# A change to a kernel

A Trainium2 kernel in raw Bass. Each change is traced through the code before it is run; then its result is given, and at the end why.

## The inputs

The reference program's inputs, by name, type and shape:

~~~text
L0_attn_x: float32 [8, 1024, 128]
L0_attn_Wq: float32 [128, 1024]
L0_attn_Wk: float32 [128, 1024]
L0_attn_Wv: float32 [128, 1024]
L0_attn_Wb: float32 [128, 8]
L0_attn_Wa: float32 [128, 8]
L0_attn_A_log: float32 [8]
L0_attn_dt_bias: float32 [8]
L0_attn_Wg: float32 [128, 1024]
L0_attn_o_norm_w: float32 [128]
L0_attn_Wo: float32 [1024, 128]
L0_attn_W_fc: float32 [128, 512]
L0_attn_W_proj: float32 [512, 128]
L0_ffn_gate_w: float32 [8, 128]
L0_ffn_expert_w: float32 [8, 128, 128]
L0_ffn_expert_b: float32 [8, 128]
L0_ffn_combine_w: float32 [128, 128]
~~~

## The kernel

This version passes the check below. Parts that the changes do not touch are left out, as marked.

~~~python
from contextlib import ExitStack
import concourse.bass as bass
from concourse import mybir
ALU = mybir.AluOpType
ACT = mybir.ActivationFunctionType
AX = mybir.AxisListType
F32 = mybir.dt.float32
F16 = mybir.dt.float16
P = 128
H = 8
HD = H * P
BANK = 512
HH = H // 2
GRP = 4
BLK = 16
ESC = 1024.0
LN_EPS, RMS_EPS = 1e-5, 1e-6
# ... lines 18 to 25 left out
def wait(eng, sem, value):
    if not isinstance(value, int) or value > 0:
        eng.wait_ge(sem, value)
def delta_moe(nc, x, Wq, Wk, Wv, Wb, Wa, A_log, dt_bias, Wg, o_norm_w, Wo, W_fc, W_proj,
              gate_w, expert_w, expert_b, combine_w, out, dram):
    B, S_LEN, D = x.shape
    T = B * S_LEN // P
    CH = S_LEN // P
    NG = T // GRP
    DFF = W_fc.shape[1]
    NF = DFF // P
    NE = gate_w.shape[0]
# ... lines 38 to 40 left out
    out_t = out.rearrange("b s d -> (b s) d")
    y_d, hT_d, xp_d, al_d, ce_d, x1_d, tT_d = (dram[k] for k in ("y", "hT", "xp", "al", "ce", "x1", "tT"))
    with ExitStack() as ctx:
        def sb(name, shape, dt=F32):
            return ctx.enter_context(nc.sbuf_tensor(name, shape, dt))
        sems = {}
        def sem(name):
            if name not in sems:
                sems[name] = nc.alloc_semaphore(name=name)
            return sems[name]
# ... lines 51 to 54 left out
        bank = [ctx.enter_context(nc.psum_tensor(f"bank{i}", [P, BANK], F32)) for i in range(8)]
        ident = sb("ident", [P, P])
# ... lines 57 to 59 left out
        mhalf = sb("mhalf", [P, 64])
# ... lines 61 to 68 left out
        W_ARENA = 28 * HD
        arena = sb("arena", [P, W_ARENA])
        with ExitStack() as c1:
# ... lines 72 to 93 left out
            def _(sp):
# ... lines 95 to 120 left out
            def _(pool):
# ... lines 122 to 178 left out
            def _(dve):
                v = nc.vector
                cnt = [0]
                def link(ins):
                    cnt[0] += 1
                    ins.then_inc(sem("v1"), 1)
                    dve.wait_ge(sem("v1"), cnt[0])
# ... lines 186 to 263 left out
            def _(act):
# ... lines 265 to 267 left out
                def z_group(g, k):
# ... lines 269 to 274 left out
                    a.copy(z[:, bass.ds(g * GRP, GRP), :].rearrange("p t k -> p (t k)"),
                           bank[4 + k][:, 0:GRP * 2 * H]).then_inc(sem("z_ready"), 1)
# ... lines 277 to 289 left out
            def _(pe):
# ... lines 291 to 318 left out
        with ExitStack() as c2:
# ... lines 320 to 347 left out
            hT = c2.enter_context(nc.sbuf_tensor("hT", [P, 2, P], F32))
# ... lines 349 to 362 left out
            hh = lambda a, f: a[:, f * BANK:(f + 1) * BANK]
# ... lines 364 to 395 left out
            def _(sp):
# ... lines 397 to 400 left out
                def body(tau, p):
                    a, c = tau + 1, tau - 1
                    if isinstance(tau, int) and tau == -1:
                        load_h(0, 0)
                    if live("a", tau):
                        wait(sp, sem("scan"), a)
                        sp.dma_start(alb[:], al_d[bass.ds(a * H, H)].rearrange("(o h) i -> o (h i)", o=1)
                                     .broadcast_to([P, HD])).then_inc(sem("al_in"), 16)
                        if not isinstance(tau, int) or a + 1 < T:
                            load_h(a + 1, p)
                    if live("c", tau):
                        wait(sp, sem("xp_ready"), c)
                        wait(sp, made("GT"), at("GT", c - 1, 1))
                        sp.dma_start(hTc[:], hT_d[bass.ds(c, 1)].rearrange("a p i -> p (a i)")).then_inc(sem("hTc_in"), 16)
                        sp.dma_start(yt[:], y_d[bass.ds(c, 1)].rearrange("a p i -> p (a i)")).then_inc(sem("y_in"), 16)
                        sp.wait_ge(sem("xp_ready"), c + 1)
                        sp.dma_start(xp_d[bass.ds(c, 1)].rearrange("a p i -> p (a i)"), xpt[:]).then_inc(sem("xp_out"), 16)
# ... lines 418 to 424 left out
                sp.wait_ge(sem("xp_out"), 16 * T)
            @bB.tensor
            def _(pe):
                mm = nc.tensor.matmul
                def heads(name, tau, f, t, lhs, rhs):
                    claim(pe, name, tau, f)
                    for j in range(HH):
                        h = f * HH + j
                        ins = mm(ps(name, f)[:, j * P:j * P + P], lhs(h), rhs(h), start=(j == 0), stop=(j == HH - 1),
                                 skip_group_check=True)
# ... lines 435 to 437 left out
                def project(name, tau, f, w, lhs):
                    claim(pe, name, tau, f)
                    mm(ps(name, f), lhs, hh(w, f), start=True, stop=True).then_inc(made(name), 1)
# ... lines 441 to 454 left out
                def body(tau, p):
# ... lines 456 to 475 left out
                    for n in range(BLK - 1):
                        if Bs:
# ... lines 478 to 482 left out
                            mm(SUB[:, 0:P], ident16[:], identp8[:].rearrange("p h c -> p (h c)"), start=True, stop=False,
                               skip_group_check=True)
                            for h in range(H):
                                rhs = identp[:] if n == 0 else Tp[:, h, :]
                                ins = mm(SUB[:, h * BLK:(h + 1) * BLK], col(Nbd)(h), rhs, start=False, stop=(h == H - 1),
                                         skip_group_check=True)
# ... lines 489 to 494 left out
                        elif C and n < 4:
                            pe.wait_ge(read("D"), at("D", c, f))
# ... lines 497 to 516 left out
                    for lv in range(3):
                        if Bs:
                            for f in range(2):
                                if lv == 0:
                                    pe.wait_ge(sem("Nhi"), upto(b, f))
                                else:
                                    pe.wait_ge(read(f"T{lv - 1}"), at(f"T{lv - 1}", b, f))
# ... lines 524 to 535 left out
                        if Bs:
                            for f in range(2):
                                pe.wait_ge(read(f"X{lv}"), at(f"X{lv}", b, f))
# ... lines 539 to 542 left out
                    if Bs:
                        pe.wait_ge(sem("Nlo"), b + 1)
                        for f in range(2):
# ... lines 546 to 549 left out
                            mm(o, ident16[:], ident4[:].rearrange("p h c -> p (h c)"), start=False, stop=False,
                               skip_group_check=True)
# ... lines 552 to 571 left out
            def _(act):
                a_ = nc.scalar
                def body(tau, p):
# ... lines 575 to 577 left out
                    def take(name, t, f, dst, func=ACT.Copy, scale=1.0):
                        act.wait_ge(made(name), at(name, t, f))
                        a_.activation(hh(dst, f), ps(name, f), func, scale=scale).then_inc(read(name), 1)
                    if Bs:
                        for f in range(2):
# ... lines 583 to 585 left out
                            a_.copy(hh(Nhi, f), hh(N32, f)).then_inc(sem("Nhi"), 1)
# ... lines 587 to 591 left out
                    for n in range(BLK - 1):
                        if Bs:
                            act.wait_ge(sem("sub_made"), (BLK - 1) * b + n + 1)
                            a_.copy(Tp[:].rearrange("p h c -> p (h c)"), SUB[:, 0:P]).then_inc(sem("sub"), 1)
# ... lines 596 to 639 left out
            def _(dve):
                v = nc.vector
                def body(tau, p):
# ... lines 643 to 648 left out
                    if Bs:
                        for f in range(2):
                            dve.wait_ge(made("G"), at("G", b, f))
                            dve.wait_ge(sem("Ebn"), b + 1)
                            v.tensor_tensor(hh(N32, f), ps("G", f), hh(N32, f), ALU.mult).then_inc(read("G"), 1)
                        for f in range(2):
                            dve.wait_ge(made("QK"), at("QK", b, f))
                            wait(dve, made("PD"), at("PD", b - 2, f))
                            v.tensor_tensor(hh(Pm[p], f), ps("QK", f), hh(Eb, f), ALU.mult).then_inc(read("QK"), 1)
                    if C:
                        wait(dve, read("SU"), at("SU", c - 1, 1))
                        v.tensor_copy(cur[:], tab[:, bass.ds(c, 1), :].rearrange("p a k -> p (a k)")).then_inc(sem("cur"), 1)
                        dve.wait_ge(sem("cur"), c + 1)
                        for f in range(2):
                            dve.wait_ge(made("KS"), at("KS", c, f))
                            wait(dve, made("D"), at("D", c - 1, f))
# ... lines 665 to 671 left out
                    for n in range(BLK - 1):
                        f = n % 2
                        if A and n == 2:
                            dve.wait_ge(sem("ksq"), a + 1)
                            wait(dve, sem("rk"), a)
                            v.tensor_reduce(ksum[:], hv(sq), AX.X, ALU.add).then_inc(sem("ksum"), 1)
# ... lines 678 to 693 left out
                        elif A and n == 10:
# ... lines 695 to 699 left out
                            v.tensor_tensor_scan(Eb, alb[:], bI[:], 0.0, ALU.mult, ALU.add).then_inc(sem("scan"), 1)
                        elif C and n == 12:
                            dve.wait_ge(sem("osq"), c + 1)
                            v.tensor_reduce(osum[:], hv(osq), AX.X, ALU.add).then_inc(sem("osum"), 1)
                        elif A and n == 13:
                            dve.wait_ge(sem("qsq"), a + 1)
                            v.tensor_reduce(qsum[:], hv(sq), AX.X, ALU.add).then_inc(sem("qsum"), 1)
                            dve.wait_ge(sem("qsum"), a + 1)
                            v.tensor_scalar(ssq[:, bass.ds(a, 1), :].rearrange("p a h -> p (a h)"), qsum[:], RMS_EPS, None,
                                            ALU.add).then_inc(sem("ssq_ready"), 1)
                    if Bs:
                        dve.wait_ge(sem("sub"), (BLK - 1) * (b + 1))
                        wait(dve, made("E"), at("E", b - 1, 1))
                        v.tensor_tensor(Tm.rearrange("p (h g c) -> p h g c", h=H, c=BLK),
                                        Tp[:].rearrange("p h (a c) -> p h a c", a=1).broadcast_to([P, H, P // BLK, BLK]),
                                        maskbd[:].rearrange("p (a g c) -> p a g c", a=1, c=BLK).broadcast_to([P, H, P // BLK, BLK]),
                                        ALU.mult).then_inc(sem("Tbd"), 1)
                    for lv in range(3):
                        if Bs:
                            for f in range(2):
                                dve.wait_ge(made(f"X{lv}"), at(f"X{lv}", b, f))
# ... lines 721 to 724 left out
                                v.tensor_tensor(h4(hh(Xm, f)), h4(ps(f"X{lv}", f)), bcm(mask[lv]), ALU.mult
                                                ).then_inc(read(f"X{lv}"), 1)
# ... lines 727 to 730 left out
                    if C:
# ... lines 732 to 734 left out
                        v.tensor_tensor(xpt[:], AUX[:, 0:P], yt[:], ALU.add).then_inc(sem("xp_ready"), 1)
                    if Bs:
                        for f in range(2):
                            dve.wait_ge(made("C"), at("C", b, f))
                            wait(dve, made("D"), at("D", b - 1, f))
                            v.scalar_tensor_tensor(hh(UF, f), ps("C", f), 1.0 / ESC, hh(Um, f), ALU.mult, ALU.add
# ... lines 741 to 743 left out
            def _(pool):
                g = nc.gpsimd
                bch = lambda cols: cols.rearrange("p (h a) -> p h a", a=1).broadcast_to([P, H, P])
                def body(tau, p):
# ... lines 748 to 750 left out
                    if Bs:
                        pool.wait_ge(sem("Nhi"), upto(b, 1))
                        wait(pool, sem("sub_made"), (BLK - 1) * b)
                        g.tensor_tensor(hv(Nbd), hv(Nhi), maskbd[:].rearrange("p (a c) -> p a c", a=1).broadcast_to([P, H, P]),
                                        ALU.mult).then_inc(sem("Nbd"), 1)
                        g.tensor_tensor(Nlo, N32, Nhi, ALU.subtract).then_inc(sem("Nlo"), 1)
                    if A:
# ... lines 758 to 762 left out
                        g.tensor_tensor(hv(bI[:]), ident[:].rearrange("p (a c) -> p a c", a=1).broadcast_to([P, H, P]),
                                        bch(tab[:, bass.ds(a, 1), 0:H].rearrange("p a h -> p (a h)")), ALU.mult
                                        ).then_inc(sem("bI"), 1)
                        pool.wait_ge(sem("ksum"), a + 1)
                        g.tensor_tensor(ksum[:], ksum[:], keps[:], ALU.add).then_inc(sem("kpe"), 1)
                        pool.wait_ge(sem("kpe"), a + 1)
                        g.tensor_tensor(rk[:], ksum[:], mhalf[:, 0:H], ALU.pow).then_inc(sem("rk"), 1)
# ... lines 770 to 776 left out
                    if A:
# ... lines 778 to 781 left out
                        g.tensor_tensor(N32, bI[:], Eb, ALU.subtract).then_inc(sem("Ebn"), 1)
                        wait(pool, made("SU"), at("SU", a - 2, 1))
                        pool.wait_ge(sem("kh"), a + 1)
                        g.tensor_tensor(hv(kw[q]), hv(kbuf), hv(Eb)[:, :, P - 1:P].broadcast_to([P, H, P]), ALU.mult
                                        ).then_inc(sem("kw"), 1)
                    if C:
# ... lines 788 to 792 left out
                        step(g.tensor_tensor(o[:, 0, :], ssq[:, bass.ds(c, 1), :].rearrange("p a h -> p (a h)"),
                                             mhalf[:, 0:H], ALU.pow), 1)
# ... lines 795 to 797 left out
                        pool.wait_ge(sem("osum"), c + 1)
                        step(g.tensor_tensor(o[:, 3, :], o[:, 2, :], osum[:], ALU.mult), 4)
                        step(g.tensor_tensor(o[:, 3, :], o[:, 3, :], keps[:], ALU.add), 5)
                        step(g.tensor_tensor(o[:, 4, :], o[:, 3, :], mhalf[:, 0:H], ALU.pow), 6)
                        g.tensor_tensor(o[:, 4, :], o[:, 4, :], o[:, 1, :], ALU.mult).then_inc(sem("r"), 1)
                        pool.wait_ge(sem("r"), c + 1)
                        pool.wait_ge(read("GT"), at("GT", c, 1))
# ... lines 805 to 820 stand in the diff
            gwT = cutt(NE)
            sm = cutt(12 * GRP).rearrange("p (k t) -> p k t", k=12)
# ... lines 823 to 837 stand in the diff
                sp.dma_start(wfc, W_fc).then_inc(sem("m_w"), 16)
# ... lines 839 to 930 stand in the diff
                pe.wait_ge(sem("m_w"), 48)
# ... lines 932 to 1002 stand in the diff
                pool.wait_ge(sem("e_wt"), 1)
# ... lines 1004 to 1015 stand in the diff
                cnt = [0]
                def link(ins):
# ... lines 1018 to 1023 stand in the diff
                link(v.tensor_reduce(red, c8(pr), AX.X, ALU.add))
                link(v.reciprocal(red, red))
                link(v.tensor_tensor(c8(pr), c8(pr), bce(red), ALU.mult))
                dve.wait_ge(sem("e_io"), 1)
                link(v.tensor_copy(wt, pr))
                for oh in (oh1, oh2):
                    link(v.tensor_reduce(red, c8(wt), AX.X, ALU.max))
                    link(v.tensor_tensor(c8(sc), c8(wt), bce(red), ALU.is_equal))
                    link(v.tensor_tensor(sc, sc, io, ALU.mult))
                    link(v.tensor_reduce(red, c8(sc), AX.X, ALU.max))
                    link(v.tensor_tensor(c8(oh), c8(sc), bce(red), ALU.is_equal))
# ... lines 1035 to 1058 stand in the diff
                act.wait_ge(sem("e_sh"), 1)
                a_.activation(pr, pr, ACT.Exp).then_inc(sem("e_ex"), 1)
                for f in range(2):
                    act.wait_ge(sem("e_wp"), f + 1)
# ... lines 1063 to 1081 stand in the diff
            def _(pe):
                mm = nc.tensor.matmul
                pe.wait_ge(sem("e_w"), 48)
                for f in range(2):
                    for j in range(HE):
                        e = f * HE + j
                        ins = nc.tensor.transpose(bank[f][:, j * P:j * P + P], ews[:, e * P:e * P + P], ident[:])
# ... lines 1089 to 1115 stand in the diff
        "L0_ffn_gate_w", "L0_ffn_expert_w", "L0_ffn_expert_b", "L0_ffn_combine_w"]
def kernel(**inputs):
    import numpy as _np
    import concourse.bacc as _bacc
    from concourse.bass_utils import run_bass_kernel_spmd as _run
    nc = _bacc.Bacc("TRN2", target_bir_lowering=False, num_devices=1)
    arrays, args = {}, []
    for name in _INS:
# ... lines 1124 to 1129 left out
    dram = {k: nc.dram_tensor(f"scratch_{k}", s, F32, kind="Internal").ap() for k, s in (
# ... lines 1131 to 1135 left out
~~~

## The check

Each version is built for the chip and then run in the instruction-level simulator with its race detector on. The run must end, and the outputs must be finite and agree with the reference within bounds. A version can fail by a data race, a semaphore race, a deadlock, NaN or inf, wrong values, a read of memory that it has not written, or a refusal by the build. The simulator fills memory that was never written with NaN and refuses most reads of bytes that still belong to an earlier tile. The race detector takes semaphore waits and drains, with what follows from them, as order. Queue order serves between TensorE's matmuls and transposes, except in the row-tile case below; on another engine it does not order a compute instruction's write after an earlier compute instruction's read, whatever the distance. It also counts as data races, when nothing orders them, two engines on one PSUM bank and 32-partition quadrant, reads included; two matmuls from different row tiles of one tiling mode into one bank and quadrant; and two Pool instructions in which different Q7 cores both read or both write the same 16 partitions, the cores being counted from each operand's start partition. A wait on an engine's compute instruction covers its earlier compute instructions. Most reads of SBUF or PSUM bytes last written under another tensor's name are refused, padding included.

## Change 1, to the kernel above

~~~diff
--- before.py
+++ after.py
@@ -805,16 +805,32 @@
                         g.tensor_tensor(hv(osq), hv(gbuf), bch(o[:, 4, :]), ALU.mult).then_inc(sem("sgr"), 1)
                 run(pool, body)
         end_program()
+        def groups(eng, body, lag):
+            first = lag + 2 - lag % 2
+            last = NG - 2 + NG % 2
+            for g in range(first):
+                body(g, g % 2)
+            with eng.Fori(first, last - 1, 2) as g0:
+                body(g0, 0)
+                body(g0 + 1, 1)
+            for g in range(last, NG + lag):
+                body(g, g % 2)
+        def within(g):
+            return not isinstance(g, int) or 0 <= g < NG
+        GW = GRP * P
+        t4 = lambda a: a.rearrange("p (t d) -> p t d", t=GRP)
+        gsl = lambda d, g: d[bass.ds(g * GRP, GRP)].rearrange("t p d -> p t d")
         with ExitStack() as c3:
             off3 = [0]
             def cutt(n):
                 off3[0] += n
                 assert off3[0] <= W_ARENA
                 return arena[:, off3[0] - n:off3[0]]
-            GW = GRP * P
-            two = lambda: [cutt(GW) for _ in range(2)]
-            xg, xpg = two(), two()
-            sqg, mg, mTg, x1g, tg, tTg = cutt(GW), cutt(GW), cutt(GW), two(), cutt(GW), two()
+            xg = [cutt(GW) for _ in range(2)]
+            xpg = [cutt(GW) for _ in range(2)]
+            xsg = [cutt(GW) for _ in range(2)]
+            sqg, mg, mTg, tg, x1g = (cutt(GW) for _ in range(5))
+            tTg = [cutt(GW) for _ in range(2)]
             h1, h2 = cutt(NF * GW), cutt(NF * GW)
             wfc = cutt(DFF)
             wpj = cutt(NF * P).rearrange("p (j n) -> p j n", j=NF)
@@ -823,15 +839,7 @@
             st3 = cutt(GRP * 6).rearrange("p (t s) -> p t s", s=6)
             gws = cutt(P)
             lg = cutt(T * NE).rearrange("p (t e) -> p t e", e=NE)
-            t4 = lambda a: a.rearrange("p (t d) -> p t d", t=GRP)
             bcd = lambda a: a.rearrange("p (t a) -> p t a", a=1).broadcast_to([P, GRP, P])
-            gsl = lambda d, g: d[bass.ds(g * GRP, GRP)].rearrange("t p d -> p t d")
-            def groups(eng, body):
-                for g in range(2):
-                    body(g, g)
-                with eng.Fori(2, NG - 1, 2) as g0:
-                    body(g0, 0)
-                    body(g0 + 1, 1)
             b3 = c3.enter_context(nc.Block())
             @b3.sync
             def _(sp):
@@ -839,92 +847,108 @@
                 sp.dma_start(wpj, W_proj.rearrange("(j p) n -> p j n", p=P)).then_inc(sem("m_w"), 16)
                 sp.dma_start(gws[0:NE, :], gate_w).then_inc(sem("m_w"), 16)
                 def body(g, k):
-                    wait(sp, sem("m_x1"), g - 1)
+                    wait(sp, sem("xs_sum"), g - 1)
+                    wait(sp, sem("m_m"), g - 1)
                     sp.dma_start(t4(xg[k]), x_t[bass.ds(g * GW, GW), :].rearrange("(t p) d -> p t d", p=P)
                                  ).then_inc(sem(f"m_in{k}"), 16)
                     sp.dma_start(t4(xpg[k]), gsl(xp_d, g)).then_inc(sem(f"m_in{k}"), 16)
-                groups(sp, body)
+                groups(sp, body, 0)
             @b3.gpsimd
             def _(pool):
                 g_ = nc.gpsimd
                 def body(g, k):
-                    pool.wait_ge(sem(f"m_in{k}"), 16 * (g - k) + 32)
-                    g_.tensor_tensor(sqg, xpg[k], xpg[k], ALU.mult).then_inc(sem("m_sq"), 1)
-                    pool.wait_ge(sem("m_ms"), g + 1)
-                    g_.tensor_tensor(sm[:, 1, :], sm[:, 0, :], mhalf[:, 0:GRP], ALU.pow).then_inc(sem("m_r"), 1)
-                    for j in range(NF):
-                        pool.wait_ge(sem("m_relu"), NF * g + j + 1)
-                        if j == 0:
-                            wait(pool, sem("m_pj"), g)
-                        g_.tensor_tensor(h2[:, j * GW:(j + 1) * GW], h1[:, j * GW:(j + 1) * GW],
-                                         h1[:, j * GW:(j + 1) * GW], ALU.mult).then_inc(sem("m_h2"), 1)
-                    pool.wait_ge(sem("m_var"), g + 1)
-                    g_.tensor_tensor(sm[:, 6, :], sm[:, 5, :], mhalf[:, 0:GRP], ALU.pow).then_inc(sem("m_r3"), 1)
-                groups(pool, body)
+                    if within(g):
+                        pool.wait_ge(sem(f"m_in{k}"), 16 * (g - k) + 32)
+                        wait(pool, sem("m_ssum"), g)
+                        g_.tensor_tensor(sqg, xpg[k], xpg[k], ALU.mult).then_inc(sem("m_sq"), 1)
+                        pool.wait_ge(sem("m_ms"), g + 1)
+                        g_.tensor_tensor(sm[:, 1, :], sm[:, 0, :], mhalf[:, 0:GRP], ALU.pow).then_inc(sem("m_r"), 1)
+                    if within(g - 1):
+                        for j in range(NF):
+                            pool.wait_ge(sem("m_relu"), NF * (g - 1) + j + 1)
+                            if j == 0:
+                                wait(pool, sem("m_pj"), g - 1)
+                            g_.tensor_tensor(h2[:, j * GW:(j + 1) * GW], h1[:, j * GW:(j + 1) * GW],
+                                             h1[:, j * GW:(j + 1) * GW], ALU.mult).then_inc(sem("m_h2"), 1)
+                    if within(g - 2):
+                        pool.wait_ge(sem("m_var"), g - 1)
+                        g_.tensor_tensor(sm[:, 6, :], sm[:, 5, :], mhalf[:, 0:GRP], ALU.pow).then_inc(sem("m_r3"), 1)
+                groups(pool, body, 2)
             @b3.vector
             def _(dve):
                 v = nc.vector
-                NL = 8
                 def body(g, k):
-                    def link(ins, i):
-                        ins.then_inc(sem("m_v"), 1)
-                        dve.wait_ge(sem("m_v"), NL * g + i)
-                    dve.wait_ge(sem("m_sq"), g + 1)
-                    link(v.tensor_reduce(sm[:, 0, :], t4(sqg), AX.X, ALU.add), 1)
-                    v.tensor_scalar(sm[:, 0, :], sm[:, 0, :], 1.0 / D, RMS_EPS, ALU.mult, ALU.add).then_inc(sem("m_ms"), 1)
-                    dve.wait_ge(sem("m_r"), g + 1)
-                    wait(dve, sem("m_mTp"), g)
-                    v.tensor_tensor(t4(mg), t4(xpg[k]), bcd(sm[:, 1, :]), ALU.mult).then_inc(sem("m_m"), 1)
-                    dve.wait_ge(sem("m_in0" if k == 0 else "m_in1"), 16 * (g - k) + 32)
-                    wait(dve, sem(f"x1_out{k}"), 8 * (g - k))
-                    link(v.tensor_tensor(x1g[k], xg[k], xpg[k], ALU.add), 2)
-                    dve.wait_ge(sem("m_pj"), g + 1)
-                    v.tensor_tensor(x1g[k], x1g[k], bank[6][:, :], ALU.add).then_inc(sem("m_x1"), 1)
-                    dve.wait_ge(sem("m_x1"), g + 1)
-                    for j in range(GRP):
-                        ins = v.bn_stats(st3[:, j, :], x1g[k][:, j * P:j * P + P])
-                    link(ins, 3)
-                    v.tensor_tensor(sm[:, 2, :], st3[:, :, 1], st3[:, :, 4], ALU.add)
-                    v.tensor_tensor(sm[:, 4, :], st3[:, :, 2], st3[:, :, 5], ALU.add)
-                    link(v.tensor_tensor(sm[:, 3, :], st3[:, :, 1], st3[:, :, 4], ALU.subtract), 4)
-                    v.tensor_scalar(sm[:, 7, :], sm[:, 2, :], 0.5, None, ALU.mult)
-                    link(v.scalar_tensor_tensor(sm[:, 3, :], sm[:, 3, :], 0.25, sm[:, 3, :], ALU.mult, ALU.mult), 5)
-                    link(v.scalar_tensor_tensor(sm[:, 5, :], sm[:, 4, :], 1.0 / D, sm[:, 3, :], ALU.mult, ALU.add), 6)
-                    v.tensor_scalar(sm[:, 5, :], sm[:, 5, :], LN_EPS, None, ALU.add).then_inc(sem("m_var"), 1)
-                    wait(dve, sem("m_tTp"), g)
-                    link(v.tensor_tensor(t4(tg), t4(x1g[k]), bcd(sm[:, 7, :]), ALU.subtract), 7)
-                    dve.wait_ge(sem("m_r3"), g + 1)
-                    link(v.tensor_tensor(t4(tg), t4(tg), bcd(sm[:, 6, :]), ALU.mult), 8)
-                    v.memset(sm[:, 8, :], 0.0).then_inc(sem("m_t"), 1)
-                    dve.wait_ge(sem("m_lgp"), g + 1)
-                    v.tensor_copy(lg[:, bass.ds(g * GRP, GRP), :].rearrange("p t e -> p (t e)"),
-                                  bank[7][:, 0:GRP * NE]).then_inc(sem("m_lg"), 1)
-                groups(dve, body)
+                    if within(g):
+                        dve.wait_ge(sem("m_sq"), g + 1)
+                        wait(dve, sem("m_r"), g)
+                        v.tensor_reduce(sm[:, 0, :], t4(sqg), AX.X, ALU.add).then_inc(sem("m_ssum"), 1)
+                        dve.wait_ge(sem("m_ssum"), g + 1)
+                        v.tensor_scalar(sm[:, 0, :], sm[:, 0, :], 1.0 / D, RMS_EPS, ALU.mult, ALU.add).then_inc(sem("m_ms"), 1)
+                    if within(g - 2):
+                        c = g - 2
+                        def link(ins, i):
+                            ins.then_inc(sem("m_v"), 1)
+                            dve.wait_ge(sem("m_v"), 6 * c + i)
+                        dve.wait_ge(sem("m_pj"), c + 1)
+                        wait(dve, sem("x1_out"), 16 * c)
+                        dve.wait_ge(sem("xs_sum"), c + 1)
+                        v.tensor_tensor(x1g, xsg[k], bank[6][:, :], ALU.add).then_inc(sem("m_x1"), 1)
+                        dve.wait_ge(sem("m_x1"), c + 1)
+                        for j in range(GRP):
+                            ins = v.bn_stats(st3[:, j, :], x1g[:, j * P:j * P + P])
+                        link(ins, 1)
+                        v.tensor_tensor(sm[:, 2, :], st3[:, :, 1], st3[:, :, 4], ALU.add)
+                        v.tensor_tensor(sm[:, 4, :], st3[:, :, 2], st3[:, :, 5], ALU.add)
+                        link(v.tensor_tensor(sm[:, 3, :], st3[:, :, 1], st3[:, :, 4], ALU.subtract), 2)
+                        v.tensor_scalar(sm[:, 7, :], sm[:, 2, :], 0.5, None, ALU.mult)
+                        link(v.scalar_tensor_tensor(sm[:, 3, :], sm[:, 3, :], 0.25, sm[:, 3, :], ALU.mult, ALU.mult), 3)
+                        link(v.scalar_tensor_tensor(sm[:, 5, :], sm[:, 4, :], 1.0 / D, sm[:, 3, :], ALU.mult, ALU.add), 4)
+                        v.tensor_scalar(sm[:, 5, :], sm[:, 5, :], LN_EPS, None, ALU.add).then_inc(sem("m_var"), 1)
+                        wait(dve, sem("m_tTp"), c)
+                        link(v.tensor_tensor(t4(tg), t4(x1g), bcd(sm[:, 7, :]), ALU.subtract), 5)
+                        dve.wait_ge(sem("m_r3"), c + 1)
+                        v.tensor_tensor(t4(tg), t4(tg), bcd(sm[:, 6, :]), ALU.mult).then_inc(sem("m_t"), 1)
+                    if within(g):
+                        dve.wait_ge(sem("m_r"), g + 1)
+                        wait(dve, sem("m_mTp"), g)
+                        v.tensor_tensor(t4(mg), t4(xpg[k]), bcd(sm[:, 1, :]), ALU.mult).then_inc(sem("m_m"), 1)
+                        dve.wait_ge(sem(f"m_in{k}"), 16 * (g - k) + 32)
+                        v.tensor_tensor(xsg[k], xg[k], xpg[k], ALU.add).then_inc(sem("xs_sum"), 1)
+                    if within(g - 3):
+                        dve.wait_ge(sem("m_lgp"), g - 2)
+                        v.tensor_copy(lg[:, bass.ds((g - 3) * GRP, GRP), :].rearrange("p t e -> p (t e)"),
+                                      bank[7][:, 0:GRP * NE]).then_inc(sem("m_lg"), 1)
+                groups(dve, body, 3)
             @b3.scalar
             def _(act):
                 a_ = nc.scalar
                 act.wait_ge(sem("m_gwp"), 1)
                 a_.copy(gwT, bank[7][:, 0:NE]).then_inc(sem("m_gwT"), 1)
                 def body(g, k):
-                    act.wait_ge(sem("m_mTp"), g + 1)
-                    wait(act, sem("m_fc"), NF * g)
-                    a_.copy(mTg, bank[0][:, :]).then_inc(sem("m_mT"), 1)
-                    for j in range(NF):
-                        act.wait_ge(sem("m_fc"), NF * g + j + 1)
-                        if j == 0:
-                            wait(act, sem("m_h2"), NF * g)
-                        a_.activation(h1[:, j * GW:(j + 1) * GW], bank[1 + j][:, :], ACT.Relu).then_inc(sem("m_relu"), 1)
-                    act.wait_ge(sem("m_x1"), g + 1)
-                    act.dma_start(gsl(x1_d, g), t4(x1g[k])).then_inc(sem(f"x1_out{k}"), 16)
-                    act.wait_ge(sem("m_tTp"), g + 1)
-                    wait(act, sem(f"tT_out{k}"), 8 * (g - k))
-                    wait(act, sem("m_lgp"), g - 1)
-                    a_.copy(tTg[k], bank[5][:, :]).then_inc(sem("m_tT"), 1)
-                    act.wait_ge(sem("m_tT"), g + 1)
-                    act.dma_start(gsl(tT_d, g), t4(tTg[k])).then_inc(sem(f"tT_out{k}"), 16)
-                groups(act, body)
-                for n in ("x1_out0", "x1_out1", "tT_out0", "tT_out1"):
-                    act.wait_ge(sem(n), 8 * NG)
+                    if within(g - 1):
+                        for j in range(NF):
+                            act.wait_ge(sem("m_fc"), NF * (g - 1) + j + 1)
+                            if j == 0:
+                                wait(act, sem("m_h2"), NF * (g - 1))
+                            a_.activation(h1[:, j * GW:(j + 1) * GW], bank[1 + j][:, :], ACT.Relu).then_inc(sem("m_relu"), 1)
+                    if within(g - 2):
+                        act.wait_ge(sem("m_x1"), g - 1)
+                        act.dma_start(gsl(x1_d, g - 2), t4(x1g)).then_inc(sem("x1_out"), 16)
+                    if within(g):
+                        act.wait_ge(sem("m_mTp"), g + 1)
+                        wait(act, sem("m_fc"), NF * g)
+                        a_.copy(mTg, bank[0][:, :]).then_inc(sem("m_mT"), 1)
+                    if within(g - 3):
+                        c, kc = g - 3, 1 - k
+                        act.wait_ge(sem("m_tTp"), c + 1)
+                        wait(act, sem(f"tT_out{kc}"), 8 * (c - kc))
+                        wait(act, sem("m_lgp"), c - 1)
+                        a_.copy(tTg[kc], bank[5][:, :]).then_inc(sem("m_tT"), 1)
+                        act.wait_ge(sem("m_tT"), c + 1)
+                        act.dma_start(gsl(tT_d, c), t4(tTg[kc])).then_inc(sem(f"tT_out{kc}"), 16)
+                groups(act, body, 3)
+                for n, v in (("x1_out", 16 * NG), ("tT_out0", 8 * NG), ("tT_out1", 8 * NG)):
+                    act.wait_ge(sem(n), v)
             @b3.tensor
             def _(pe):
                 mm = nc.tensor.matmul
@@ -932,71 +956,85 @@
                 nc.tensor.transpose(bank[7][:, 0:NE], gws[0:NE, :], ident[0:NE, 0:NE]).then_inc(sem("m_gwp"), 1)
                 pe.wait_ge(sem("m_gwT"), 1)
                 def body(g, k):
-                    pe.wait_ge(sem("m_m"), g + 1)
-                    for j in range(GRP):
-                        ins = nc.tensor.transpose(bank[0][:, j * P:j * P + P], mg[:, j * P:j * P + P], ident[:])
-                    ins.then_inc(sem("m_mTp"), 1)
-                    pe.wait_ge(sem("m_mT"), g + 1)
-                    for j in range(NF):
-                        wait(pe, sem("m_relu"), NF * g - NF + j + 1)
-                        mm(bank[1 + j][:, :], wfc[:, j * P:j * P + P], mTg, start=True, stop=True).then_inc(sem("m_fc"), 1)
-                    pe.wait_ge(sem("m_h2"), NF * g + NF)
-                    for t in range(GRP):
+                    if within(g - 1):
+                        pe.wait_ge(sem("m_mT"), g)
                         for j in range(NF):
-                            ins = mm(bank[6][:, t * P:t * P + P], h2[:, j * GW + t * P:j * GW + (t + 1) * P], wpj[:, j, :],
-                                     start=(j == 0), stop=(j == NF - 1))
-                    ins.then_inc(sem("m_pj"), 1)
-                    pe.wait_ge(sem("m_t"), g + 1)
-                    for j in range(GRP):
-                        ins = nc.tensor.transpose(bank[5][:, j * P:j * P + P], tg[:, j * P:j * P + P], ident[:])
-                    ins.then_inc(sem("m_tTp"), 1)
-                    pe.wait_ge(sem("m_tT"), g + 1)
-                    wait(pe, sem("m_lg"), g)
-                    for j in range(GRP):
-                        ins = mm(bank[7][:, j * NE:(j + 1) * NE], tTg[k][:, j * P:j * P + P], gwT,
-                                 start=(j == 0), stop=(j == GRP - 1), skip_group_check=True)
-                    ins.then_inc(sem("m_lgp"), 1)
-                groups(pe, body)
+                            wait(pe, sem("m_relu"), NF * (g - 2) + j + 1)
+                            mm(bank[1 + j][:, :], wfc[:, j * P:j * P + P], mTg, start=True, stop=True).then_inc(sem("m_fc"), 1)
+                    if within(g - 3):
+                        pe.wait_ge(sem("m_t"), g - 2)
+                        wait(pe, sem("m_tT"), g - 3)
+                        for j in range(GRP):
+                            ins = nc.tensor.transpose(bank[5][:, j * P:j * P + P], tg[:, j * P:j * P + P], ident[:])
+                        ins.then_inc(sem("m_tTp"), 1)
+                    if within(g - 2):
+                        pe.wait_ge(sem("m_h2"), NF * (g - 2) + NF)
+                        wait(pe, sem("m_x1"), g - 2)
+                        for t in range(GRP):
+                            for j in range(NF):
+                                ins = mm(bank[6][:, t * P:t * P + P], h2[:, j * GW + t * P:j * GW + (t + 1) * P], wpj[:, j, :],
+                                         start=(j == 0), stop=(j == NF - 1))
+                        ins.then_inc(sem("m_pj"), 1)
+                    if within(g):
+                        pe.wait_ge(sem("m_m"), g + 1)
+                        wait(pe, sem("m_mT"), g)
+                        for j in range(GRP):
+                            ins = nc.tensor.transpose(bank[0][:, j * P:j * P + P], mg[:, j * P:j * P + P], ident[:])
+                        ins.then_inc(sem("m_mTp"), 1)
+                    if within(g - 3):
+                        c, kc = g - 3, 1 - k
+                        pe.wait_ge(sem("m_tT"), c + 1)
+                        wait(pe, sem("m_lg"), c)
+                        for j in range(GRP):
+                            ins = mm(bank[7][:, j * NE:(j + 1) * NE], tTg[kc][:, j * P:j * P + P], gwT,
+                                     start=(j == 0), stop=(j == GRP - 1), skip_group_check=True)
+                        ins.then_inc(sem("m_lgp"), 1)
+                groups(pe, body, 3)
         end_program()
         with ExitStack() as c4:
-            off4 = [T * NE]
             lgoff = off3[0] - T * NE
+            lgf = arena[:, lgoff:lgoff + T * NE]
+            off4 = [lgoff + T * NE]
             def cute(n):
                 off4[0] += n
                 assert off4[0] <= W_ARENA
                 return arena[:, off4[0] - n:off4[0]]
-            lgf = arena[:, lgoff:lgoff + T * NE]
-            off4[0] = lgoff + T * NE
             c8 = lambda a: a.rearrange("p (t e) -> p t e", e=NE)
             pr, wt, sc, oh1, oh2, io = (cute(T * NE) for _ in range(6))
             red = cute(T)
             bce = lambda a: a.rearrange("p (t a) -> p t a", a=1).broadcast_to([P, T, NE])
             off4[0] = 0
             EW = NE * P
-            lim = lgoff
-            ews, ewT, ebb = cute(EW), cute(EW), cute(EW)
+            ews, ewT = cute(EW), cute(EW)
             cws, cwT = cute(P), cute(P)
-            pre, act_o, wtd = cute(EW), cute(EW), cute(EW)
-            mix, mixT = cute(P), cute(P)
+            act_o = [cute(EW) for _ in range(2)]
+            wtd = [cute(EW) for _ in range(2)]
+            mix4 = [cute(GW) for _ in range(2)]
+            mixT = cute(GW)
             tT4 = [cute(GW) for _ in range(2)]
             x14 = [cute(GW) for _ in range(2)]
             ot4 = [cute(GW) for _ in range(2)]
-            assert off4[0] <= lim, (off4[0], lim)
+            brow = arena[:, off4[0] - EW:off4[0]]
+            assert off4[0] <= lgoff
             HE = NE // 2
+            BF = mybir.dt.bfloat16
+            bpart = c4.enter_context(nc.sbuf_tensor("bpart", [1, 3, EW], BF))
+            ones3 = c4.enter_context(nc.sbuf_tensor("ones3", [1, P], BF))
             bE = c4.enter_context(nc.Block())
             @bE.sync
             def _(sp):
                 sp.dma_start(ews.rearrange("p (e h) -> p e h", e=NE), expert_w.rearrange("e d h -> d e h")).then_inc(sem("e_w"), 16)
                 sp.dma_start(cws, combine_w).then_inc(sem("e_w"), 16)
-                sp.dma_start(ebb, expert_b.rearrange("(a e) d -> a (e d)", a=1).broadcast_to([P, EW])).then_inc(sem("e_w"), 16)
+                sp.dma_start(brow[0:1, :], expert_b.rearrange("(a e) d -> a (e d)", a=1)).then_inc(sem("e_w"), 16)
                 def body(g, k):
-                    wait(sp, sem("e_ot"), GRP * (g - 1))
+                    wait(sp, sem("e_ot"), g - 1)
                     sp.dma_start(t4(tT4[k]), gsl(tT_d, g)).then_inc(sem(f"e_in{k}"), 16)
                     sp.dma_start(t4(x14[k]), gsl(x1_d, g)).then_inc(sem(f"e_in{k}"), 16)
-                groups(sp, body)
+                groups(sp, body, 0)
             @bE.gpsimd
             def _(pool):
                 g_ = nc.gpsimd
+                g_.memset(ones3[:], 1.0).then_inc(sem("e_one"), 1)
                 for e in range(NE):
                     ins = g_.memset(c8(io)[:, :, e:e + 1], float(NE - e))
                 ins.then_inc(sem("e_io"), 1)
@@ -1004,12 +1042,13 @@
                 def body(g, k):
                     for j in range(GRP):
                         t = g * GRP + j
-                        pool.wait_ge(sem("e_act"), t + 1)
-                        wait(pool, sem("e_mix"), t)
-                        g_.tensor_tensor(wtd.rearrange("p (e d) -> p e d", e=NE), act_o.rearrange("p (e d) -> p e d", e=NE),
+                        pool.wait_ge(sem("e_act"), t * 2 + 2)
+                        wait(pool, sem("e_mix"), t - 1)
+                        g_.tensor_tensor(wtd[j % 2].rearrange("p (e d) -> p e d", e=NE),
+                                         act_o[j % 2].rearrange("p (e d) -> p e d", e=NE),
                                          c8(wt)[:, bass.ds(t, 1), :].rearrange("p a (e o) -> p (a e) o", o=1)
                                          .broadcast_to([P, NE, P]), ALU.mult).then_inc(sem("e_wtd"), 1)
-                groups(pool, body)
+                groups(pool, body, 0)
             @bE.vector
             def _(dve):
                 v = nc.vector
@@ -1018,6 +1057,14 @@
                     cnt[0] += 1
                     ins.then_inc(sem("e_v"), 1)
                     dve.wait_ge(sem("e_v"), cnt[0])
+                dve.wait_ge(sem("e_w"), 48)
+                for i in range(3):
+                    with nc.allow_low_precision("exact parts"):
+                        link(v.tensor_copy(bpart[:, i, :], brow[0:1, :]))
+                    if i < 2:
+                        link(v.tensor_tensor(brow[0:1, :], brow[0:1, :], bpart[:, i, :], ALU.subtract))
+                v.memset(red, 0.0).then_inc(sem("e_bias"), 1)
+                dve.wait_ge(sem("e_bias"), 1)
                 link(v.tensor_reduce(red, c8(lgf), AX.X, ALU.max))
                 v.tensor_tensor(c8(pr), c8(lgf), bce(red), ALU.subtract).then_inc(sem("e_sh"), 1)
                 dve.wait_ge(sem("e_ex"), 1)
@@ -1035,24 +1082,28 @@
                     link(v.scalar_tensor_tensor(wt, oh, -2.0, wt, ALU.mult, ALU.add))
                 link(v.tensor_tensor(oh1, oh1, oh2, ALU.add))
                 v.tensor_tensor(wt, oh1, pr, ALU.mult).then_inc(sem("e_wt"), 1)
-                dve.wait_ge(sem("e_w"), 48)
                 def body(g, k):
-                    for j in range(GRP):
-                        t = g * GRP + j
-                        wait(dve, sem("e_act"), t)
-                        for f in range(2):
-                            dve.wait_ge(sem("e_hp"), 2 * t + f + 1)
-                            v.tensor_tensor(hh(pre, f), bank[2 * (j % 2) + f][:, :], hh(ebb, f), ALU.add).then_inc(sem("e_pre"), 1)
-                        dve.wait_ge(sem("e_wtd"), t + 1)
-                        wait(dve, sem("e_mTp"), t)
-                        v.tensor_reduce(mix, wtd.rearrange("p (e d) -> p d e", e=NE), AX.X, ALU.add).then_inc(sem("e_mix"), 1)
-                        dve.wait_ge(sem("e_op"), t + 1)
-                        if j == 0:
-                            dve.wait_ge(sem(f"e_in{k}"), 16 * (g - k) + 32)
-                            wait(dve, sem(f"o_out{k}"), 8 * (g - k))
-                        v.tensor_tensor(ot4[k][:, j * P:j * P + P], bank[6][:, 0:P], x14[k][:, j * P:j * P + P],
-                                        ALU.add).then_inc(sem("e_ot"), 1)
-                groups(dve, body)
+                    if within(g):
+                        for j in range(GRP):
+                            t = g * GRP + j
+                            dve.wait_ge(sem("e_wtd"), t + 1)
+                            if j == 0:
+                                wait(dve, sem("e_mTp"), g - 1)
+                            v.tensor_reduce(mix4[k][:, j * P:j * P + P], wtd[j % 2].rearrange("p (e d) -> p d e", e=NE),
+                                            AX.X, ALU.add).then_inc(sem("e_mix"), 1)
+                            if j == 1 and within(g - 1):
+                                c, kc = g - 1, 1 - k
+                                dve.wait_ge(sem("e_op"), c + 1)
+                                dve.wait_ge(sem(f"e_in{kc}"), 16 * (c - kc) + 32)
+                                wait(dve, sem(f"o_out{kc}"), 8 * (c - kc))
+                                v.tensor_tensor(ot4[kc], bank[6][:, :], x14[kc], ALU.add).then_inc(sem("e_ot"), 1)
+                    elif within(g - 1):
+                        c, kc = g - 1, 1 - k
+                        dve.wait_ge(sem("e_op"), c + 1)
+                        dve.wait_ge(sem(f"e_in{kc}"), 16 * (c - kc) + 32)
+                        wait(dve, sem(f"o_out{kc}"), 8 * (c - kc))
+                        v.tensor_tensor(ot4[kc], bank[6][:, :], x14[kc], ALU.add).then_inc(sem("e_ot"), 1)
+                groups(dve, body, 1)
             @bE.scalar
             def _(act):
                 a_ = nc.scalar
@@ -1063,19 +1114,30 @@
                     a_.copy(hh(ewT, f), bank[f][:, :]).then_inc(sem("e_wT"), 1)
                 act.wait_ge(sem("e_wp"), 3)
                 a_.copy(cwT, bank[2][:, 0:P]).then_inc(sem("e_wT"), 1)
+                def store(c, kc):
+                    act.wait_ge(sem("e_ot"), c + 1)
+                    act.dma_start(out_t[bass.ds(c * GW, GW), :].rearrange("(t p) d -> p t d", p=P), t4(ot4[kc])
+                                  ).then_inc(sem(f"o_out{kc}"), 16)
                 def body(g, k):
-                    for j in range(GRP):
-                        t = g * GRP + j
-                        act.wait_ge(sem("e_pre"), 2 * t + 2)
-                        wait(act, sem("e_wtd"), t)
-                        a_.activation(act_o, pre, ACT.Silu).then_inc(sem("e_act"), 1)
-                        act.wait_ge(sem("e_mTp"), t + 1)
-                        wait(act, sem("e_op"), t)
-                        a_.copy(mixT, bank[5][:, 0:P]).then_inc(sem("e_mT"), 1)
-                    act.wait_ge(sem("e_ot"), GRP * g + GRP)
-                    act.dma_start(out_t[bass.ds(g * GW, GW), :].rearrange("(t p) d -> p t d", p=P), t4(ot4[k])
-                                  ).then_inc(sem(f"o_out{k}"), 16)
-                groups(act, body)
+                    if within(g):
+                        for j in range(GRP):
+                            t = g * GRP + j
+                            wait(act, sem("e_wtd"), t - 1)
+                            for f in range(2):
+                                act.wait_ge(sem("e_hp"), 2 * t + f + 1)
+                                a_.activation(hh(act_o[j % 2], f), bank[2 * (j % 2) + f][:, :], ACT.Silu).then_inc(sem("e_act"), 1)
+                            if j == 0 and within(g - 1):
+                                act.wait_ge(sem("e_mTp"), g)
+                                wait(act, sem("e_op"), g - 1)
+                                a_.copy(mixT, bank[5][:, :]).then_inc(sem("e_mT"), 1)
+                            if j == 3 and within(g - 1):
+                                store(g - 1, 1 - k)
+                    elif within(g - 1):
+                        act.wait_ge(sem("e_mTp"), g)
+                        wait(act, sem("e_op"), g - 1)
+                        a_.copy(mixT, bank[5][:, :]).then_inc(sem("e_mT"), 1)
+                        store(g - 1, 1 - k)
+                groups(act, body, 1)
                 for n in ("o_out0", "o_out1"):
                     act.wait_ge(sem(n), 8 * NG)
             @bE.tensor
@@ -1089,27 +1151,43 @@
                     ins.then_inc(sem("e_wp"), 1)
                 nc.tensor.transpose(bank[2][:, 0:P], cws, ident[:]).then_inc(sem("e_wp"), 1)
                 pe.wait_ge(sem("e_wT"), 3)
-                def experts(t, g, k, j):
-                    if j == 0:
+                pe.wait_ge(sem("e_bias"), 1)
+                pe.wait_ge(sem("e_one"), 1)
+                def mixed(c):
+                    pe.wait_ge(sem("e_mix"), GRP * c + GRP)
+                    wait(pe, sem("e_mT"), c)
+                    for j in range(GRP):
+                        ins = nc.tensor.transpose(bank[5][:, j * P:j * P + P], mix4[c_par[0]][:, j * P:j * P + P], ident[:])
+                    ins.then_inc(sem("e_mTp"), 1)
+                def combine(c):
+                    pe.wait_ge(sem("e_mT"), c + 1)
+                    wait(pe, sem("e_ot"), c)
+                    for j in range(GRP):
+                        ins = mm(bank[6][:, j * P:j * P + P], mixT[:, j * P:j * P + P], cwT, start=(j == 0), stop=(j == GRP - 1),
+                                 skip_group_check=True)
+                    ins.then_inc(sem("e_op"), 1)
+                c_par = [0]
+                def body(g, k):
+                    c_par[0] = 1 - k
+                    if within(g):
                         pe.wait_ge(sem(f"e_in{k}"), 16 * (g - k) + 32)
-                    for f in range(2):
-                        wait(pe, sem("e_pre"), 2 * (t - 2) + f + 1)
-                        mm(bank[2 * (j % 2) + f][:, :], tT4[k][:, j * P:j * P + P], hh(ewT, f), start=True, stop=True
-                           ).then_inc(sem("e_hp"), 1)
-                def body(g, k):
-                    for j in range(GRP):
-                        t = g * GRP + j
-                        if j == 0:
-                            experts(t, g, k, 0)
-                        if j + 1 < GRP:
-                            experts(t + 1, g, k, j + 1)
-                        pe.wait_ge(sem("e_mix"), t + 1)
-                        wait(pe, sem("e_mT"), t)
-                        nc.tensor.transpose(bank[5][:, 0:P], mix, ident[:]).then_inc(sem("e_mTp"), 1)
-                        pe.wait_ge(sem("e_mT"), t + 1)
-                        wait(pe, sem("e_ot"), t)
-                        mm(bank[6][:, 0:P], mixT, cwT, start=True, stop=True).then_inc(sem("e_op"), 1)
-                groups(pe, body)
+                        for j in range(GRP):
+                            t = g * GRP + j
+                            for f in range(2):
+                                wait(pe, sem("e_act"), 2 * (t - 2) + f + 1)
+                                o = bank[2 * (j % 2) + f][:, :]
+                                mm(o, tT4[k][:, j * P:j * P + P], hh(ewT, f), start=True, stop=False)
+                                for i in range(3):
+                                    ins = mm(o, ones3[:], bpart[:, i, f * BANK:(f + 1) * BANK], start=False, stop=(i == 2))
+                                ins.then_inc(sem("e_hp"), 1)
+                            if j == 1 and within(g - 1):
+                                mixed(g - 1)
+                            if j == 2 and within(g - 1):
+                                combine(g - 1)
+                    elif within(g - 1):
+                        mixed(g - 1)
+                        combine(g - 1)
+                groups(pe, body, 1)
         end_program()
 _INS = ["L0_attn_x", "L0_attn_Wq", "L0_attn_Wk", "L0_attn_Wv", "L0_attn_Wb", "L0_attn_Wa", "L0_attn_A_log",
         "L0_attn_dt_bias", "L0_attn_Wg", "L0_attn_o_norm_w", "L0_attn_Wo", "L0_attn_W_fc", "L0_attn_W_proj",
~~~

### Trace

1. The hunks, in order.
   - Helpers: `groups(eng, body, lag)` gains `lag` and a tail; `within`, `GW`, `t4` and `gsl` move out.
   - c3 buffers: new `xsg` pair; `x1g` becomes single.
   - c3 SP: input reuse waits on `xs_sum` and `m_m`.
   - c3 Pool: stages at g, g-1, g-2; new `m_ssum` wait.
   - c3 DVE: stages at g, g-2, g-3; `link` counts `m_v` with `6 * c + i` in place of `NL * g + i`.
   - c3 ACT and PE: lags 1 to 3, banks 0 to 7, one `x1_out`.
   - c4 buffers: `act_o`, `wtd` and `mix4` in pairs; `brow` over the arena's tail; new `bpart`, `ones3` in bf16.
   - c4 engines: bias by K=1 matmuls, `e_act` twice per tile, mix, combine and output per group with lag 1.

2. Loop bounds. With lag 3, `first = 3 + 2 - 1 = 4`, so `body(0,0)`, `body(1,1)`, `body(2,0)`, `body(3,1)` run unrolled. With lag 2 or 0, first is 4 or 2; with lag 1 it is 2. Parity k equals g % 2 in all of these, because the loop starts at an even g. The tail runs `last` to `NG + lag - 1`, with `within` dropping stages that do not exist. The guards inside the loop are always true, and the ranges hold at both ends: with `NG` even, the loop covers g up to NG-3 and the tail starts at NG-2.

3. c3 inputs. Does SP overwrite `xpg[k]` too early? For g=2 it waits for `xs_sum` 1 and `m_m` 1. Both follow DVE's reads for group 0, and DVE had waited on `m_sq`, so Pool's read is over as well. The two DMAs on `m_in{k}` are awaited at the full 32 before the next pair can be issued. The Trainium skill warns that a shared DMA semaphore can be satisfied by a later transfer's partial counts; here that later pair is gated behind the consumers.

4. c3 front half. `sqg` is rewritten after `m_ssum` g, `sm[:, 0, :]` after `m_r` g, `mg` after `m_mTp` g, bank 0 after `m_mT` g, and `mTg` after `m_fc` NF*g. Each value names the preceding group's reader, so these buffers close.

5. c3 first trips, for a cycle among engines at g=0 to 2. PE `body(1)` does fc(0) after `m_mT` 1 from ACT `body(0)`; ACT `body(1)` produces relu(0); Pool `body(1)` produces h2(0). PE `body(2)` does fc(1), then pj(0), giving `m_pj` 1. DVE `body(2)` runs the reduction for g=2, then c=0: `m_pj` 1 is met, and `xs_sum` 1 came from `body(0)`. Pool needs `m_ms` 3, which DVE posts before c=0, then h2(1), then `m_var` 1. Everything in trip 2 can proceed.

6. DVE `m_v` in c=0. The links are, by quoted place: after `bn_stats`, `link(ins, 1)`; `sm[:, 3, :]` subtract, `2`; the first `scalar_tensor_tensor`, `3`; the second, `4`; the `tg` subtract, `5`. The final multiply is `.then_inc(sem("m_t"), 1)` with no link. That makes five increments. Waits are 1, 2, 3, 4, 5 with c=0, all met; `m_v` ends at 5.

7. DVE `m_v` in c=1, reached in `body(3, 1)`. Does the count agree with the factor 6? The front reduction for g=3 passes. `m_pj` 2 comes from PE `body(3)` pj(1). `x1_out` 16 comes from ACT `body(2)`, which stores group 0. `xs_sum` 2 came from `body(1)`. `x1g` is written, the four `bn_stats` follow, and `link(ins, 1)` increments `m_v` to 6. It then executes `dve.wait_ge(sem("m_v"), 6 * c + i)`, that is 6*1 + 1 = 7.
   The value is 6, and the only later increments sit behind this wait on the same engine.

8. Can something else supply the missing increment? The removed code used `NL = 8` with links 1 to 8, eight increments per group, so it matched exactly with `m_v` starting at 0 and no other contributor. Every line of the new DVE body is printed, and no other printed c3 engine names `m_v`. The wait of 7 therefore cannot be met. With DVE held, Pool stops at `m_var` 2 and PE at `m_t` 2 or later semaphores.

9. Does a race appear before that point? `x1g` waits for all earlier stores through `16 * c`; `xsg[k]` is rewritten for g only after `m_x1` c+1 is awaited on DVE for c = g-2. `sm[:, 7, :]` is covered by link 3, `sm[:, 6, :]` by `m_r3` and `m_var`, and bank 6 by `m_x1` g-2. Bank 5 and bank 7 reuse wait on `m_tT` and `m_lg`. None of these leaves an unordered pair.

10. c4, which is built though not reached. `bpart` is [1, 3, EW] bf16, written by three copies of `brow`, whose row 0 came by DMA under `e_w` 48; `ones3` is set by Pool under `e_one`. Moving and stationary operands are both bf16 in SBUF on partition 0, legal for TensorE. The low-precision copy is inside `allow_low_precision`. The bias matmuls accumulate with `start=False` after the `start=True` matmul in the same bank, all on TensorE; the Trainium skill says matmuls complete in program order, and the two tile sizes are not row tiles of one mode.

11. c4 counters. `e_act` rises by 2 per tile, with Pool waiting on `t * 2 + 2` and PE on `2 * (t - 2) + f + 1`. `wtd` waits on `e_mix` t-1, `mix4[k]` on `e_mTp` g-1, bank 5 on `e_mT` c, and bank 6 on `e_ot` c. `brow` shares bytes with `ot4`, but DVE finishes its linked bias reads first. These agree.

12. Forecast. The fault in step 7 is certain on every schedule: DVE posts five `m_v` increments per group but expects six, and waits for 7 with 6 posted in group 1. Nothing ahead of it looks like a refusal or a race. The run should stop with the engines waiting for ever.

Verdict before the run: it deadlocks (chance of passing: 3 in 100).

### Result

The version deadlocked.

~~~text
DeadlockException: Deadlock detected!
simulate(): machine quiescent with 14 timeline(s) still parked — deadlock:
  Core 0: DVE waits for an instruction of its own.
  The program has branches, so an instruction said to be still to come may never run.
  Core 0: DVE is stuck at I-5995 (TensorTensor, kernel.py:900): m_v (Sem117) is 6 and must be >= 7. DVE I-5997 (TensorTensor, kernel.py:902) would add 1, but comes 2 instructions after this wait, on the same engine; 33 more instructions would add to it.
  Core 0: PE is stuck at I-6600 (EventSemaphore, just before ke
~~~

## Trying a fix

Step 7 already found it: DVE's first link of group 1 brings `m_v` to 6, and `6 * c + i` asks for 7, as in the message, whose end is cut. The factor must equal the five links per group; correcting it needs no added instruction.

~~~diff
--- before.py
+++ after.py
@@ -889,5 +889,5 @@
                         def link(ins, i):
                             ins.then_inc(sem("m_v"), 1)
-                            dve.wait_ge(sem("m_v"), 6 * c + i)
+                            dve.wait_ge(sem("m_v"), 5 * c + i)
                         dve.wait_ge(sem("m_pj"), c + 1)
                         wait(dve, sem("x1_out"), 16 * c)
~~~

With five links per group, `5 * c + i` equals the count after each link, so group 1 waits for 6 to 10 and later groups follow. The value stays exact, so each link still orders the reads after its writes. The risk lies in code not yet reached: the tail of `groups`, and c4 with its bf16 K=1 bias matmuls and reuse of `brow`. Their waits agree on paper, which makes a pass likely. Chance of passing: 85 in 100.

The patched version passed the check.

The pass confirms that the count was the only fault the check met, and it exercises the tail of `groups` and the c4 code behind it; the patched version was not run on a chip. The patch cures the fault: each `link` still waits for its own increment, so no order is lost or added and no overlap given up. c4's `link` keeps its own `cnt` and needs no mending.

## Why change 1 failed

A wait for at least a count can be met only by increments that have run or can still run while it waits; one queued behind the wait on its own engine cannot, as the code and the message bear out. Before the change `NL` equalled the links per group, which protected the count. A chip would be harmed too: the Trainium skill's hang page lists unsatisfiable semaphore waits as a cause of hangs. On a chip this was not run.

The trace in hindsight. Steps 6 and 7 decided it.

Step 8 is false in "PE at `m_t` 2 or later semaphores". PE's `body(3, 1)` does fc(2), the `tg` transposes for group 0 and pj(1), then waits for `m_m` 4. DVE posts that only after its stuck c=1 block, so PE never reaches `m_t` 2, which belongs to `body(4, 0)`.

Step 1 misplaces `brow`: it is not at the arena's tail but ends where the `ot4` cuts end, at or below `lgoff`, with `lg` and the routing buffers above it; step 11 has the overlap with `ot4` right. Step 1 also says that `within` moves out, though the diff adds it as a new helper, and it gives ACT and PE in c3 lags 1 to 3, though both also have a stage at g.

Step 10's words on row tiles were partly a guess. The patched version, which differs from the failing one only in the factor, settles in the simulator the doubts closed in steps 9 to 11; the chip is not run.

To carry over. When a rewrite adds, removes or redirects increments that a loop's waits count, recount the increments posted per loop trip and compare them with the multiplier in the wait, testing the second trip, since the first trip multiplies it by zero.
